# A change to a kernel

A Trainium2 kernel in raw Bass. Each change is traced through the code before it is run; then its result is given, and at the end why.

## The inputs

The reference program's inputs, by name, type and shape:

~~~text
L0_attn_x: float32 [8, 1024, 256]
L0_attn_W_in: float32 [256, 512]
L0_attn_b_in: float32 [512]
L0_attn_conv_w: float32 [256, 1, 4]
L0_attn_conv_b: float32 [256]
L0_attn_W_bc: float32 [256, 32]
L0_attn_b_bc: float32 [32]
L0_attn_W_dt: float32 [256, 256]
L0_attn_b_dt: float32 [256]
L0_attn_A_log: float32 [256, 16]
L0_attn_D: float32 [256]
L0_attn_W_out: float32 [256, 256]
L0_attn_b_out: float32 [256]
L0_attn_ln_g: float32 [256]
L0_attn_ln_b: float32 [256]
L0_ffn_gate_w: float32 [256, 8]
L0_ffn_w1: float32 [8, 256, 512]
L0_ffn_b1: float32 [8, 512]
L0_ffn_ln1_g: float32 [8, 512]
L0_ffn_ln1_b: float32 [8, 512]
L0_ffn_w2: float32 [8, 512, 256]
L0_ffn_b2: float32 [8, 256]
L0_ffn_ln_g: float32 [256]
L0_ffn_ln_b: float32 [256]
~~~

## The kernel

This version passes the check below. Parts that the changes do not touch are left out, as marked.

~~~python
import numpy as np
import concourse.bass as bass
from concourse import mybir
from contextlib import ExitStack, contextmanager
ALU = mybir.AluOpType
ACT = mybir.ActivationFunctionType
AX = mybir.AxisListType
F32 = mybir.dt.float32
BF16 = mybir.dt.bfloat16
I32 = mybir.dt.int32
BATCH, SEQ, DIM, STATE, TAPS = 8, 1024, 256, 16, 4
EXPERTS, HIDDEN = 8, 512
P = 128
EPS = 1e-5
KD = DIM // P
KH = HIDDEN // P
TOKENS = BATCH * SEQ
TILES = TOKENS // P
CHUNK = 512
TPC = CHUNK // P
CHUNKS = TOKENS // CHUNK
PAIRS = STATE // 2
SORTED = 2 * TILES + EXPERTS
LAG = 2
FFN_TURNS = SORTED + LAG
MAMBA_TURNS = CHUNKS * PAIRS
LOADED = FFN_TURNS + 2
GROUP = 8
TURNS = TILES // GROUP
PARTS = 3
BC = 2 * STATE
TASKS = ["ssm0", "ssm1", "gate0", "bc", "dt0", "dt1", "gate1", None]
OUT_TURNS = [3, 4]
CONV_TURN = TASKS.index("ssm1") + 1
DT_TAKEN = TASKS.index("dt1") + 1
CONSTS = 21
class Chain:
    def __init__(self, eng, sem):
        self.eng, self.sem, self.base, self.n = eng, sem, 0, 0
    def mark(self, ins):
        ins.then_inc(self.sem, 1)
        self.n += 1
    def wait(self):
        self.eng.wait_ge(self.sem, self.base + self.n)
    @contextmanager
    def turn(self, i, turns, per_turn):
        base, n = self.base, self.n
        self.base, self.n = base + n + i * per_turn, 0
        yield
        assert self.n == per_turn, (self.n, per_turn)
        self.base, self.n = base, n + turns * per_turn
def build_program(nc, x, W_in, b_in, conv_w, conv_b, W_bc, b_bc, W_dt, b_dt, A_log, D_skip, W_out, b_out,
# ... lines 53 to 55 left out
    xnT_d = nc.dram_tensor("xnT_d", [CHUNKS + 2, P, KD * CHUNK], F32).ap()
    sorted_x = nc.dram_tensor("sorted_x", [LOADED * P, DIM], F32).ap()
    sorted_y = nc.dram_tensor("sorted_y", [FFN_TURNS * P, DIM], F32).ap()
    mamba_d = nc.dram_tensor("mamba_d", [TOKENS + CHUNK, DIM], F32).ap()
    b1_parts_d = nc.dram_tensor("b1_parts_d", [PARTS, EXPERTS * HIDDEN], BF16).ap()
    b2_parts_d = nc.dram_tensor("b2_parts_d", [PARTS, EXPERTS * DIM], BF16).ap()
    ctx = ExitStack()
    with ctx:
        def sb(name, shape, dt=F32):
            return ctx.enter_context(nc.sbuf_tensor(name, shape, dt))
        def pb(name, shape):
            return ctx.enter_context(nc.psum_tensor(name, shape, F32))
        def sem(name):
            return ctx.enter_context(nc.semaphore(name))
# ... lines 70 to 84 left out
        b_bc_sb = sb("b_bc_sb", [PARTS * BC, 1])
        A_sb = sb("A_sb", [P, KD, STATE])
        D_sb = sb("D_sb", [P, KD])
        diagD = sb("diagD", [P, KD, P])
        ident = sb("ident", [P, P])
        before = sb("before", [P, P])
# ... lines 91 to 102 left out
            def __init__(self, tensor, size):
                self.tensor, self.size, self.at = tensor, size, 0
            def take(self, *shape):
                n = int(np.prod(shape))
                v = self.tensor[:, self.at:self.at + n]
                self.at += n
                assert self.at <= self.size, (self.at, self.size)
                if len(shape) == 2:
                    return v.rearrange("p (a b) -> p a b", a=shape[0])
                if len(shape) == 3:
                    return v.rearrange("p (a b c) -> p a b c", a=shape[0], b=shape[1])
                return v
# ... lines 115 to 119 left out
        h_sb = scan_area.take(2, KD, CHUNK)
        hC = scan_area.take(2, KD, CHUNK)
        xT_in = scan_area.take(KD, CHUNK)
        gate_silu = [scan_area.take(KD, CHUNK) for _ in range(2)]
# ... lines 124 to 154 left out
        place_f = early.take(TILES, 2)
        h_last = sb("h_last", [P, KD, STATE])
        xin = sb("xin", [P, DIM])
        ffn_xT = sb("ffn_xT", [P, KD, P])
        h_norm = sb("h_norm", [P, HIDDEN])
        h_T = sb("h_T", [P, KH, P])
# ... lines 161 to 175 left out
        psTr = [psH, psT]
        names = """gate_zero w_small w_mamba w_ffn w_end biases_in b_split b_split_out b_rows_in consts_pool zeros_ready
            zero_fill x_in ve_ready sqrt_ready xn_ready tr_ready T_copied logits_done xT_store0 xT_store1
            scores_ready exp_ready chosen_ready counts_ready placed scattered dve_chain A_exp diag_ready
            xT_loaded ssm_ready gate_ready xpad_free xpad_ready gate_raw gate_done conv_ready xc_ready bc_ready
            bc_taken dt_ready bcp_ready soft_taken soft_exp soft_ready dtx_ready seed_done repB_ready repC_ready
            B_copied exp_done dbx_done scan_done hC_done sum_done y_gated out_ready mo_copied mo_stored
            xin_loaded xin_T xT_copied h_ready bn_done var_ready ve_h rstd_ready norm_done hT_done gelu_done
            y_ready y_copied y_stored pool_consts
            ex_in0 ex_in1 ey_in0 ey_in1 e_chain e_var e_sqrt e_done0 e_done1 e_store0 e_store1""".split()
        S = {n: sem(n) for n in names}
        block = ctx.enter_context(nc.Block())
        def column(v, k):
            return v.rearrange("(k p o) -> k p o", p=P, o=1)[k]
        def everywhere(v):
            return v.rearrange("(a n) -> a n", a=1).to_broadcast([P, v.shape[0]])
# ... lines 192 to 209 left out
        W_SMALL, W_MAMBA = 16 * len(small_loads), 16 * len(mamba_loads)
        W_FFN = 16 * (len(w1_loads) + len(w2_loads) + len(rep_loads))
        @block.sync
        def _(sp):
# ... lines 214 to 230 left out
            for k in range(2):
                sp.dma_start(xnT_d[CHUNKS + k].rearrange("p (n d) -> p n d", d=DIM),
                             y_out[:, :].rearrange("p (a d) -> p a d", a=1).to_broadcast([P, KD * CHUNK // DIM, DIM])
                             ).then_inc(S["zero_fill"], 16)
# ... lines 235 to 247 left out
            def load_tile(t):
                sp.wait_ge(S["xin_T"], t)
                sp.dma_start(xin[:, :], sorted_x[bass.ds(t * P, P), :]).then_inc(S["xin_loaded"], 16)
            def store_tile(u):
                sp.wait_ge(S["y_copied"], u + 1)
                sp.dma_start(sorted_y[bass.ds(u * P, P), :], y_out[:, :]).then_inc(S["y_stored"], 16)
            def load_chunk(g):
                sp.dma_start(xT_in, xnT_d[bass.ds(g, 1)].rearrange("o p (k t) -> p (o k) t", k=KD)).then_inc(S["xT_loaded"], 16)
            def store_mamba(c):
                sp.wait_ge(S["mo_copied"], 2 * c + 2)
                sp.dma_start(mamba_d[bass.ds(c * CHUNK, CHUNK), :].rearrange("(q p) d -> p q d", p=P),
                             mo_stage[:, :].rearrange("p (q d) -> p q d", d=DIM)).then_inc(S["mo_stored"], 16)
# ... lines 260 to 266 left out
            with sp.Fori(0, BATCH) as b:
                for half in range(2):
                    for pr in range(PAIRS):
                        c = b * 2 + half
                        u = c * PAIRS + pr
                        load_tile(u + 2)
# ... lines 273 to 275 left out
                        if pr == TASKS.index("gate1"):
                            sp.wait_ge(S["gate_ready"], 2 * c + 4)
                            load_chunk(c + 2)
            store_mamba(CHUNKS)
            with sp.Fori(MAMBA_TURNS, FFN_TURNS) as u:
                load_tile(u + 2)
                store_tile(u)
            sp.wait_ge(S["xin_loaded"], 16 * LOADED)
            sp.wait_ge(S["xT_loaded"], 16 * (CHUNKS + 2))
            sp.wait_ge(S["mo_stored"], 16 * (CHUNKS + 1) + 16)
            sp.wait_ge(S["exp_done"], CHUNKS * STATE + 2)
            sp.wait_ge(S["dbx_done"], CHUNKS * STATE + 2 + 2)
            for dst, src in end_loads:
                sp.dma_start(dst, src).then_inc(S["w_end"], 16)
            with sp.Fori(0, TILES // 4) as j:
                for q in range(2):
                    t0 = (j * 2 + q) * (2 * P)
                    sp.wait_ge(S[f"e_done{q}"], j + 1)
                    sp.dma_start(ex[q], x[bass.ds(t0, 2 * P), :].rearrange("(n p) d -> p n d", p=P)).then_inc(S[f"ex_in{q}"], 16)
                    sp.dma_start(emo[q], mamba_d[bass.ds(t0 + CHUNK, 2 * P), :].rearrange("(n p) d -> p n d", p=P)).then_inc(S[f"ex_in{q}"], 16)
            sp.wait_ge(S["e_store0"], 16 * TILES // 4 + 16)
            sp.wait_ge(S["e_store1"], 16 * TILES // 4 + 16)
        @block.gpsimd
        def _(pool):
            pool.memset(y_out[:, :], 0.0).then_inc(S["zeros_ready"], 1)
            for k in range(2):
                pool.memset([ident, before][k][:, :], 0.0 if k == 0 else 1.0).then_inc(S["pool_consts"], 1)
            pool.memset(pick[:, :, :], 0.0).then_inc(S["pool_consts"], 1)
            pool.wait_ge(S["pool_consts"], 3)
            pool.affine_select(out=ident[:, :], in_=ident[:, :], compare_op=ALU.not_equal, fill=1.0, base=0,
                               pattern=[[-1, P]], channel_multiplier=1).then_inc(S["pool_consts"], 1)
            pool.affine_select(out=before[:, :], in_=before[:, :], compare_op=ALU.is_gt, fill=0.0, base=0,
                               pattern=[[1, P]], channel_multiplier=-1).then_inc(S["pool_consts"], 1)
            for r in range(PARTS):
                pool.wait_ge(S["pool_consts"], 5 + r)
                pool.affine_select(out=pick[:, :, :], in_=pick[:, :, :], compare_op=ALU.not_equal, fill=1.0,
                                   base=-BC * r, pattern=[[-1, BC], [0, P]], channel_multiplier=1
                                   ).then_inc(S["pool_consts"], 1)
            pool.memset(ones[:, :], 1.0).then_inc(S["pool_consts"], 1)
            pool.memset(ones_bf[:, :], 1.0).then_inc(S["pool_consts"], 1)
            pool.memset(eps_col[:, :], EPS).then_inc(S["pool_consts"], 1)
            pool.memset(half_neg[:, :], -0.5).then_inc(S["pool_consts"], 1)
            pool.memset(h_norm[:, :], 0.0).then_inc(S["pool_consts"], 1)
            pool.memset(h_T[:, :, :], 0.0).then_inc(S["pool_consts"], 1)
            pool.memset(ones_e, 1.0).then_inc(S["pool_consts"], 1)
            pool.memset(not_first, 1.0).then_inc(S["pool_consts"], 1)
            pool.memset(expert_of[:, 0:LAG], 0).then_inc(S["pool_consts"], 1)
            for v, step in ((iota_e[:, :], 1), (iota_tile[:, :], P), (slots, 1)):
                pool.iota(v, pattern=[[step, v.shape[1]]], base=0, channel_multiplier=0,
                          allow_small_or_imprecise_dtypes=True).then_inc(S["pool_consts"], 1)
            pool.wait_ge(S["pool_consts"], CONSTS - 1)
            pool.memset(not_first[:, :, 0:1], 0.0).then_inc(S["pool_consts"], 1)
            pool.wait_ge(S["zero_fill"], 16 * 6)
            pool.wait_ge(S["placed"], 1)
            for i in range(TILES):
                for k in range(2):
                    pool.indirect_dma_start(
                        out=sorted_x, out_offset=bass.IndirectOffsetOnAxis(ap=place[:, i, k:k + 1], axis=0),
                        in_=xn_all[:, i, :], in_offset=None).then_inc(S["scattered"], 16)
            pool.sem_inc(S["dbx_done"], 2)
            pool.memset(gate_silu[1], 0.0).then_inc(S["gate_zero"], 1)
            def inflow_of(s, n, k, g):
                pool.wait_ge(S["B_copied"], s + 1 + 1)
                pool.wait_ge(S["scan_done"], s + 1)
                if n == 0:
                    pool.wait_ge(S["dtx_ready"], g + 1)
                pool.tensor_tensor(inflow[:, k], dtx, B_rep[:, k].rearrange("p (a t) -> p a t", a=1).to_broadcast([P, KD, CHUNK]),
                                   ALU.mult).then_inc(S["dbx_done"], 1)
            def rstd_of(u):
                pool.wait_ge(S["var_ready"], u + 1)
                pool.tensor_tensor(hve[:, :], hmv[:, 1:2], eps_col[:, :], ALU.add).then_inc(S["ve_h"], 1)
                pool.wait_ge(S["ve_h"], u + 1)
                pool.tensor_tensor(hrs[:, :], hve[:, :], half_neg[:, :], ALU.pow).then_inc(S["rstd_ready"], 1)
            for k in range(2):
                inflow_of(k, k, k, 0)
            with pool.Fori(0, BATCH) as b:
                for half in range(2):
                    for pr in range(PAIRS):
                        c = b * 2 + half
                        s = c * STATE + pr * 2
                        inflow_of(s + 2, (pr * 2 + 2) % STATE, 0, c + 1)
                        rstd_of(c * PAIRS + pr)
                        inflow_of(s + 3, (pr * 2 + 3) % STATE, 1, c + 1)
            with pool.Fori(MAMBA_TURNS, FFN_TURNS) as u:
                rstd_of(u)
            pool.wait_ge(S["y_stored"], 16 * FFN_TURNS + 16)
            pool.wait_ge(S["mo_stored"], 16 * (CHUNKS + 1) + 16)
            pool.wait_ge(S["xT_loaded"], 16 * (CHUNKS + 2))
            pool.wait_ge(S["exp_done"], CHUNKS * STATE + 2)
            pool.wait_ge(S["dbx_done"], CHUNKS * STATE + 2 + 2)
            for u in range(TILES // 2):
                if u >= 2:
                    pool.wait_ge(S[f"e_done{u % 2}"], u // 2 + 1)
                for t in range(2):
                    for k, dst in enumerate((ey1, ey2)):
                        pool.indirect_dma_start(
                            out=dst[u % 2][:, t, :], out_offset=None, in_=sorted_y,
                            in_offset=bass.IndirectOffsetOnAxis(ap=place_y[:, 2 * u + t, k:k + 1], axis=0)
                        ).then_inc(S[f"ey_in{u % 2}"], 16)
        @block.scalar
        def _(act):
            act.sem_inc(S["B_copied"], 1)
            for name in ("xT_store0", "xT_store1", "e_store0", "e_store1"):
                act.sem_inc(S[name], 16)
            for dst, src in small_loads:
                act.dma_start(dst, src).then_inc(S["w_small"], 16)
            act.wait_ge(S["pool_consts"], CONSTS)
            with act.Fori(0, TURNS) as j:
                act.wait_ge(S["ve_ready"], j + 1)
                nc.scalar.activation(rstd[:, bass.ds(j * GROUP, GROUP)], mean_var[:, bass.ds(j * GROUP, GROUP), 1],
                                     ACT.Sqrt, bias=eps_col[:, 0:1]).then_inc(S["sqrt_ready"], 1)
                for q in range(GROUP):
                    half, t = q // TPC, q % TPC
                    if t == 0:
                        act.wait_ge(S[f"xT_store{half}"], j * 16 + 16)
                    act.wait_ge(S["tr_ready"], j * GROUP + q + 1 + 1)
                    nc.scalar.activation(stage_T[half][:, :, t, :], psTr[q % 2][:, 0:KD * P].rearrange("p (k t) -> p k t", k=KD),
                                         ACT.Copy).then_inc(S["T_copied"], 1)
                    if t == TPC - 1:
                        act.wait_ge(S["T_copied"], j * GROUP + q + 1)
                        act.dma_start(xnT_d[bass.ds(j * 2 + half, 1)].rearrange("o p n -> p (o n)"),
                                      stage_T[half].rearrange("p k t n -> p (k t n)")).then_inc(S[f"xT_store{half}"], 16)
            act.wait_ge(S["scores_ready"], 1)
            nc.scalar.activation(probs, scratch, ACT.Exp).then_inc(S["exp_ready"], 1)
            act.wait_ge(S["w_small"], W_SMALL)
            nc.scalar.activation(A_sb[:, :, :], A_sb[:, :, :], ACT.Exp).then_inc(S["A_exp"], 1)
            act.wait_ge(S["A_exp"], 1)
            nc.scalar.activation(A_sb[:, :, :], A_sb[:, :, :], ACT.Copy, scale=-1.0).then_inc(S["A_exp"], 1)
            act.wait_ge(S["A_exp"], 2)
            act.sem_inc(S["gelu_done"], 1)
            act.wait_ge(S["gate_zero"], 1)
            act.sem_inc(S["gate_done"], 1)
            def copy_B(s, k):
                act.wait_ge(S["repB_ready"], s + 1)
                act.wait_ge(S["dbx_done"], s + 1)
                nc.scalar.activation(B_rep[:, k], psB[:, :], ACT.Copy).then_inc(S["B_copied"], 1)
            def decay_of(s, n, k, g, par):
                if n == 0:
                    act.wait_ge(S["dtx_ready"], g + 1)
                act.wait_ge(S["scan_done"], s + 1)
                for hd in range(KD):
                    e = nc.scalar.activation(decay[:, k, hd], dt_sb[par][:, hd], ACT.Exp, scale=A_sb[:, hd, n:n + 1])
                e.then_inc(S["exp_done"], 1)
            def copy_xT(t):
                act.wait_ge(S["xin_T"], t + 1)
                nc.scalar.activation(ffn_xT[:, :, :], psX[:, 0:KD * P].rearrange("p (k t) -> p k t", k=KD), ACT.Copy
                                     ).then_inc(S["xT_copied"], 1)
            def copy_y(u):
                act.wait_ge(S["y_ready"], u + 1)
                act.wait_ge(S["y_stored"], u * 16 + 16)
                nc.scalar.activation(y_out[:, :], psX[:, 0:DIM], ACT.Copy).then_inc(S["y_copied"], 1)
            def gelu(u):
                e = act.value_load(expert_of[0:1, bass.ds(u - 1 + LAG, 1)], min_val=0, max_val=EXPERTS - 1)
                act.wait_ge(S["hT_done"], u + 1)
                for k in range(KH):
                    a = nc.scalar.activation(h_T[:, k, :], psT[:, k * P:(k + 1) * P], ACT.Gelu,
                                             scale=g1_T[:, bass.ds(e * KH + k, 1)], bias=be1_T[:, bass.ds(e * KH + k, 1)])
                a.then_inc(S["gelu_done"], 1)
            def take(name, g, par):
                hd = int(name[-1]) if name[-1].isdigit() else 0
                if name[:3] == "ssm":
                    act.wait_ge(S["ssm_ready"], 2 * g + hd + 1)
                    act.wait_ge(S["xpad_free"], g + 1)
                    nc.scalar.activation(xpad[:, hd, TAPS - 1:], psX[:, :], ACT.Identity,
                                         bias=b_in_sb[:, hd:hd + 1]).then_inc(S["xpad_ready"], 1)
                elif name[:4] == "gate":
                    act.wait_ge(S["gate_ready"], 2 * g + hd + 1)
                    nc.scalar.activation(gate_silu[par][:, hd], psX[:, :], ACT.Identity,
                                         bias=b_in_sb[:, KD + hd:KD + hd + 1]).then_inc(S["gate_raw"], 1)
                elif name[:2] == "dt":
                    act.wait_ge(S["dt_ready"], 2 * g + hd + 1)
                    nc.scalar.activation(mid[:, hd], psX[:, :], ACT.Abs, bias=b_dt_sb[:, hd:hd + 1])
                    nc.scalar.activation(dt_sb[par][:, hd], psX[:, :], ACT.Relu, bias=b_dt_sb[:, hd:hd + 1]
                                         ).then_inc(S["soft_taken"], 1)
            def conv_silu(g):
                act.wait_ge(S["conv_ready"], g + 1)
                nc.scalar.activation(x_conv, mid, ACT.Silu).then_inc(S["xc_ready"], 1)
            def gate_silu_of(g, par):
                act.wait_ge(S["gate_raw"], 2 * g + 2)
                nc.scalar.activation(gate_silu[par], gate_silu[par], ACT.Silu).then_inc(S["gate_done"], 1)
            def soft_exp(g):
                act.wait_ge(S["soft_taken"], 2 * g + 2)
                nc.scalar.activation(mid, mid, ACT.Exp, scale=-1.0).then_inc(S["soft_exp"], 1)
            def soft_ln(g):
                act.wait_ge(S["soft_exp"], g + 1)
                nc.scalar.activation(mid, mid, ACT.Ln, bias=1.0).then_inc(S["soft_ready"], 1)
            def copy_mo(c, o):
                act.wait_ge(S["out_ready"], 2 * c + o + 1)
                if o == 0:
                    act.wait_ge(S["mo_stored"], c * 16 + 16)
                nc.scalar.activation(mo_stage[:, o * CHUNK:(o + 1) * CHUNK], psT[:, :], ACT.Copy).then_inc(S["mo_copied"], 1)
            for name in ("ssm0", "ssm1", "gate0", "gate1"):
                take(name, 0, 0)
            conv_silu(0)
            gate_silu_of(0, 0)
            take("dt0", 0, 0)
            take("dt1", 0, 0)
            soft_exp(0)
            soft_ln(0)
            for k in range(2):
                copy_B(k, k)
                decay_of(k, k, k, 0, 0)
            copy_xT(0)
            with act.Fori(0, BATCH) as b:
                for half in range(2):
                    for pr in range(PAIRS):
                        c = b * 2 + half
                        u = c * PAIRS + pr
                        s = c * STATE + pr * 2
                        g, ahead = c + 1, 1 - half
                        state = [(pr * 2 + 2 + k) % STATE for k in range(2)]
                        par = half if pr < PAIRS - 1 else ahead
                        if pr > 0:
                            if TASKS[pr - 1] == "gate0":
                                act.wait_ge(S["y_gated"], g)
                            if TASKS[pr - 1] is not None:
                                take(TASKS[pr - 1], g, ahead)
                            if pr - 1 in OUT_TURNS:
                                copy_mo(c, OUT_TURNS.index(pr - 1))
                        copy_B(s + 2, 0)
                        copy_y(u)
                        decay_of(s + 2, state[0], 0, g, par)
                        copy_xT(u + 1)
                        if pr == DT_TAKEN:
                            soft_exp(g)
                            soft_ln(g)
                        gelu(u)
                        if pr == CONV_TURN:
                            act.wait_ge(S["seed_done"], g + 1)
                            conv_silu(g)
                        if pr == PAIRS - 1:
                            gate_silu_of(g, ahead)
                        copy_B(s + 3, 1)
                        decay_of(s + 3, state[1], 1, g, par)
            for o in range(2):
                copy_mo(CHUNKS, o)
            with act.Fori(MAMBA_TURNS, FFN_TURNS) as u:
                copy_y(u)
                copy_xT(u + 1)
                gelu(u)
            with act.Fori(0, TILES // 4) as j:
                for q in range(2):
                    act.wait_ge(S["e_var"], j * 2 + q + 1)
                    nc.scalar.activation(ers[q], emv[q][:, :, :, 1], ACT.Sqrt, bias=eps_col[:, 0:1]).then_inc(S["e_sqrt"], 1)
                    act.wait_ge(S[f"e_done{q}"], j + 1 + 1)
                    act.dma_start(out[bass.ds((j * 2 + q) * (2 * P), 2 * P), :].rearrange("(n p) d -> p n d", p=P), eo[q]
                                  ).then_inc(S[f"e_store{q}"], 16)
        @block.tensor
        def _(pe):
            for name, ahead in (("tr_ready", 1), ("sum_done", 2)):
                pe.sem_inc(S[name], ahead)
            pe.wait_ge(S["pool_consts"], CONSTS)
            pe.wait_ge(S["w_small"], W_SMALL)
            def logits_of(j, q):
                t = j * GROUP + q
                pe.wait_ge(S["T_copied"], t + 1)
                for k in range(KD):
                    m = nc.tensor.matmul(psX[:, bass.ds(t * EXPERTS, EXPERTS)], stage_T[q // TPC][:, k, q % TPC, :],
                                         gate_sb[:, k, :], start=(k == 0), stop=(k == KD - 1))
                m.then_inc(S["logits_done"], 1)
            with pe.Fori(0, TURNS) as j:
                for q in range(GROUP):
                    pe.wait_ge(S["xn_ready"], j * GROUP + q + 1)
                    if q >= 2:
                        pe.wait_ge(S["T_copied"], j * GROUP + q - 1)
                    for k in range(KD):
                        m = nc.tensor.transpose(psTr[q % 2][:, k * P:(k + 1) * P],
                                                xn_turn[:, q, k * P:(k + 1) * P],
                                                ident[:, :])
                    m.then_inc(S["tr_ready"], 1)
                    if q >= 1:
                        logits_of(j, q - 1)
                logits_of(j, GROUP - 1)
            pe.wait_ge(S["chosen_ready"], 1)
            nc.tensor.matmul(psY[:, 0:CHUNK], before[:, :], scratch.rearrange("p t e -> p (t e)"), start=True, stop=True)
            nc.tensor.matmul(psY[:, CHUNK:], ones[:, :], scratch.rearrange("p t e -> p (t e)"), start=True, stop=True
                             ).then_inc(S["counts_ready"], 1)
            pe.wait_ge(S["w_mamba"], W_MAMBA)
            pe.wait_ge(S["w_ffn"], W_FFN)
            pe.wait_ge(S["b_rows_in"], 32)
            pe.wait_ge(S["diag_ready"], KD)
            def transpose_x(t):
                pe.wait_ge(S["xin_loaded"], 16 * (t + 1))
                for k in range(KD):
                    m = nc.tensor.transpose(psX[:, k * P:(k + 1) * P], xin[:, k * P:(k + 1) * P], ident[:, :])
                m.then_inc(S["xin_T"], 1)
            def transpose_h(u):
                pe.wait_ge(S["norm_done"], u + 1)
                pe.wait_ge(S["gelu_done"], u + 1)
                for k in range(KH):
                    m = nc.tensor.transpose(psT[:, k * P:(k + 1) * P], h_norm[:, k * P:(k + 1) * P], ident[:, :])
                m.then_inc(S["hT_done"], 1)
            def up(t):
                e = pe.value_load(expert_of[0:1, bass.ds(t + LAG, 1)], min_val=0, max_val=EXPERTS - 1)
                pe.wait_ge(S["xT_copied"], t + 1)
                pe.wait_ge(S["norm_done"], t + 1)
                for k in range(KD):
                    nc.tensor.matmul(psH[:, :], ffn_xT[:, k, :], w1_sb[:, bass.ds(e, 1), k, :].rearrange("p o h -> p (o h)"),
                                     start=(k == 0), stop=False)
                nc.tensor.matmul(psH[:, :], ones_bf[:, :], b1_rows[:, bass.ds(e, 1), :].rearrange("p o h -> p (o h)"),
                                 start=False, stop=True).then_inc(S["h_ready"], 1)
            def down(u, taken=None, g=None):
                e = pe.value_load(expert_of[0:1, bass.ds(u, 1)], min_val=0, max_val=EXPERTS - 1)
                if taken is not None:
                    wait_taken(taken, g)
                pe.wait_ge(S["xT_copied"], u + 1)
                pe.wait_ge(S["gelu_done"], u + 1)
                for k in range(KH):
                    nc.tensor.matmul(psX[:, 0:DIM], h_T[:, k, :], w2_sb[:, bass.ds(e, 1), k, :].rearrange("p o d -> p (o d)"),
                                     start=(k == 0), stop=False)
                nc.tensor.matmul(psX[:, 0:DIM], ones_bf[:, :], b2_rows[:, bass.ds(e, 1), :].rearrange("p o d -> p (o d)"),
                                 start=False, stop=True).then_inc(S["y_ready"], 1)
            def spread_B(s, n, par, g):
                if n == 0:
                    pe.wait_ge(S["bcp_ready"], g + 1)
                pe.wait_ge(S["B_copied"], s + 1)
                nc.tensor.matmul(psB[:, :], pick[:, n, :], bc_parts[par], start=True, stop=True).then_inc(S["repB_ready"], 1)
            def spread_C(s, n, k, par):
                pe.wait_ge(S["hC_done"], s + 1)
                nc.tensor.matmul(psC[:, k * CHUNK:(k + 1) * CHUNK], pick[:, n + STATE, :], bc_parts[par],
                                 start=True, stop=True).then_inc(S["repC_ready"], 1)
            def add_up(s, k):
                pe.wait_ge(S["hC_done"], s + 2 + 1)
                for hd in range(KD):
                    m = nc.tensor.matmul(psY[:, hd * CHUNK:(hd + 1) * CHUNK], ident[:, :], hC[:, k, hd],
                                         start=False, stop=True, skip_group_check=True)
                m.then_inc(S["sum_done"], 1)
            def seed():
                for hd in range(KD):
                    m = nc.tensor.matmul(psY[:, hd * CHUNK:(hd + 1) * CHUNK], diagD[:, hd, :], x_conv[:, hd], start=True, stop=True)
                m.then_inc(S["seed_done"], 1)
            def project(dst, weights, src, done):
                for k in range(KD):
                    m = nc.tensor.matmul(dst, weights[k], src[:, k], start=(k == 0), stop=(k == KD - 1))
                m.then_inc(S[done], 1)
            def task(name, g):
                hd = int(name[-1]) if name[-1].isdigit() else 0
                if name[:3] == "ssm":
                    pe.wait_ge(S["xT_loaded"], 16 * (g + 1))
                    project(psX[:, :], [W_in_sb[:, k, hd * P:(hd + 1) * P] for k in range(KD)], xT_in, "ssm_ready")
                elif name[:4] == "gate":
                    project(psX[:, :], [W_in_sb[:, k, DIM + hd * P:DIM + (hd + 1) * P] for k in range(KD)], xT_in, "gate_ready")
                elif name == "bc":
                    pe.wait_ge(S["xc_ready"], g + 1)
                    project(psX[0:PARTS * BC, :], [W_bc_sb[:, k, :, :].rearrange("p r n -> p (r n)") for k in range(KD)],
                            x_conv, "bc_ready")
                elif name[:2] == "dt":
                    project(psX[:, :], [W_dt_sb[:, k, hd * P:(hd + 1) * P] for k in range(KD)], x_conv, "dt_ready")
            def wait_taken(name, g):
                sem_of, count = {"ssm0": ("xpad_ready", 2 * g + 1), "ssm1": ("xpad_ready", 2 * g + 2),
                                 "gate0": ("gate_raw", 2 * g + 1), "gate1": ("gate_raw", 2 * g + 2),
                                 "bc": ("bc_taken", g + 1),
                                 "dt0": ("soft_taken", 2 * g + 1), "dt1": ("soft_taken", 2 * g + 2)}[name]
                pe.wait_ge(S[sem_of], count)
            def out_half(o):
                for q in range(2):
                    for k in range(KD):
                        at = (o * 2 + q) * P
                        m = nc.tensor.matmul(psT[:, q * DIM:(q + 1) * DIM], gated[:, k, at:at + P], W_out_sb[:, k, :],
                                             start=(k == 0), stop=(k == KD - 1))
                m.then_inc(S["out_ready"], 1)
            order = ["ssm0", "ssm1", "gate0", "gate1", "bc", "dt0", "dt1"]
            for at, name in enumerate(order):
                if at:
                    wait_taken(order[at - 1], 0)
                task(name, 0)
            wait_taken("dt1", 0)
            seed()
            for k in range(2):
                spread_B(k, k, 0, 0)
                spread_C(k, k, k, 0)
            transpose_x(0)
            up(0)
            with pe.Fori(0, BATCH) as b:
                for half in range(2):
                    for pr in range(PAIRS):
                        c = b * 2 + half
                        u = c * PAIRS + pr
                        s = c * STATE + pr * 2
                        g, ahead = c + 1, 1 - half
                        state = [(pr * 2 + 2 + k) % STATE for k in range(2)]
                        par = half if pr < PAIRS - 1 else ahead
                        spread_B(s + 2, state[0], par, g)
                        if pr - 1 in OUT_TURNS:
                            pe.wait_ge(S["mo_copied"], 2 * c + OUT_TURNS.index(pr - 1) + 1)
                        transpose_h(u)
                        down(u, TASKS[pr - 1] if pr > 0 else None, g)
                        if pr == 0:
                            pe.wait_ge(S["y_gated"], c + 1)
                            seed()
                        add_up(s, 0)
                        spread_C(s + 2, state[0], 0, par)
                        spread_B(s + 3, state[1], par, g)
                        pe.wait_ge(S["y_copied"], u + 1)
                        transpose_x(u + 1)
                        up(u + 1)
                        if TASKS[pr] is not None:
                            task(TASKS[pr], g)
                        if pr in OUT_TURNS:
                            pe.wait_ge(S["gelu_done"], u + 1 + 1)
                            out_half(OUT_TURNS.index(pr))
                        add_up(s + 1, 1)
                        spread_C(s + 3, state[1], 1, par)
            pe.wait_ge(S["y_gated"], CHUNKS + 1)
            pe.wait_ge(S["gelu_done"], MAMBA_TURNS + 1)
            for o in range(2):
                if o == 1:
                    pe.wait_ge(S["mo_copied"], 2 * CHUNKS + 1)
                out_half(o)
            pe.wait_ge(S["mo_copied"], 2 * CHUNKS + 2)
            with pe.Fori(MAMBA_TURNS, FFN_TURNS) as u:
                transpose_h(u)
                down(u)
                pe.wait_ge(S["y_copied"], u + 1)
                transpose_x(u + 1)
                up(u + 1)
        @block.vector
        def _(dve):
            V = nc.vector
            chain = Chain(dve, S["dve_chain"])
            one = lambda v, shape: v.to_broadcast(shape)
            def hold():
                V.memset(held[:, :], 0.0)
            for name, ahead in (("norm_done", 1), ("scan_done", 2), ("hC_done", 2), ("e_done0", 1), ("e_done1", 1)):
                dve.sem_inc(S[name], ahead)
            dve.wait_ge(S["biases_in"], 32)
            for r in range(PARTS):
                V.tensor_copy(bsplit_bf[:, r, :], bsplit[:, :]).then_inc(S["b_split"], 1)
                dve.wait_ge(S["b_split"], 2 * r + 1)
                if r < PARTS - 1:
                    V.tensor_tensor(bsplit[:, :], bsplit[:, :], bsplit_bf[:, r, :], ALU.subtract).then_inc(S["b_split"], 1)
                    dve.wait_ge(S["b_split"], 2 * r + 2)
            with dve.Fori(0, TURNS) as j:
                with chain.turn(j, TURNS, 2 * GROUP + 1):
                    dve.wait_ge(S["x_in"], 16 * (j + 1) + 16)
                    for q in range(GROUP):
                        chain.mark(V.bn_stats(stats[:, q, :], xn_all[:, bass.ds(j * GROUP + q, 1), :].rearrange("p o d -> p (o d)")))
                    chain.wait()
                    hold()
                    for q in range(GROUP):
                        chain.mark(V.bn_aggr(turn_mv[:, q, :], stats[:, q, :]))
                    chain.wait()
                    V.tensor_copy(mean_var[:, bass.ds(j * GROUP, GROUP), :], turn_mv[:, :, :]).then_inc(S["ve_ready"], 1)
                    dve.wait_ge(S["sqrt_ready"], j + 1)
                    r8 = rstd[:, bass.ds(j * GROUP, GROUP)]
                    chain.mark(V.reciprocal(r8, r8))
                    chain.wait()
                    for q in range(GROUP):
                        t = bass.ds(j * GROUP + q, 1)
                        v = xn_all[:, t, :].rearrange("p o d -> p (o d)")
                        if q == 0:
                            dve.wait_ge(S["tr_ready"], j * GROUP + 1)
                        V.tensor_scalar(xn_turn[:, q, :], v, mean_var[:, t, 0], rstd[:, t], ALU.subtract, ALU.mult
                                        ).then_inc(S["xn_ready"], 1)
                    for q in range(GROUP):
                        t = bass.ds(j * GROUP + q, 1)
                        v = xn_all[:, t, :].rearrange("p o d -> p (o d)")
                        V.tensor_scalar(v, v, mean_var[:, t, 0], rstd[:, t], ALU.subtract, ALU.mult)
            def step(ins):
                chain.mark(ins)
                chain.wait()
# ... lines 737 to 748 left out
            def choose(top, best):
                step(V.tensor_reduce(best[:, :], probs, AX.X, ALU.max))
                step(V.tensor_tensor(scratch, probs, per_tile(best), ALU.is_ge))
                step(V.tensor_scalar(scratch, scratch, -float(EXPERTS), None, ALU.mult))
                step(V.tensor_tensor(scratch, scratch, per_expert(iota_e), ALU.add))
                step(V.tensor_reduce(t3[:, :], scratch, AX.X, ALU.min))
                step(V.tensor_tensor(top, scratch, per_tile(t3), ALU.is_equal))
# ... lines 756 to 798 left out
            prep.base, prep.n = chain.base, chain.n
            def scan_of(s, n, k, half):
                dve.wait_ge(S["exp_done"], s + 1)
                dve.wait_ge(S["dbx_done"], s + 2 + 1)
                for hd in range(KD):
                    start = 0.0 if half == 0 else h_last[:, hd, n:n + 1]
                    a = V.tensor_tensor_scan(h_sb[:, k, hd], decay[:, k, hd], inflow[:, k, hd], start, ALU.mult, ALU.add)
                a.then_inc(S["scan_done"], 1)
            def times_C(s, n, k, half):
                dve.wait_ge(S["scan_done"], s + 2 + 1)
                if half == 0:
                    V.tensor_copy(h_last[:, :, n:n + 1], h_sb[:, k, :, CHUNK - 1:])
                dve.wait_ge(S["repC_ready"], s + 1)
                dve.wait_ge(S["sum_done"], s + 1)
                V.tensor_tensor(hC[:, k], h_sb[:, k], psC[:, k * CHUNK:(k + 1) * CHUNK].rearrange("p (a t) -> p a t", a=1)
                                .to_broadcast([P, KD, CHUNK]), ALU.mult).then_inc(S["hC_done"], 1)
            def hidden_stats(u):
                dve.wait_ge(S["h_ready"], u + 1)
                V.bn_stats(hstats[:, :], psH[:, :]).then_inc(S["bn_done"], 1)
                dve.wait_ge(S["bn_done"], u + 1)
            def hidden_aggregate():
                V.bn_aggr(hmv[:, :], hstats[:, :]).then_inc(S["var_ready"], 1)
            def hidden_norm(u):
                dve.wait_ge(S["rstd_ready"], u + 1)
                dve.wait_ge(S["hT_done"], u + 1)
                V.tensor_scalar(h_norm[:, :], psH[:, :], hmv[:, 0:1], hrs[:, 0:1], ALU.subtract, ALU.mult
                                ).then_inc(S["norm_done"], 1)
            def pad_left(zero):
                if zero:
                    V.memset(xpad[:, :, 0:TAPS - 1], 0.0).then_inc(S["xpad_free"], 1)
                else:
                    V.tensor_copy(xpad[:, :, 0:TAPS - 1], xpad[:, :, CHUNK:]).then_inc(S["xpad_free"], 1)
            def convolve(g, hd):
                dve.wait_ge(S["xpad_ready"], 2 * g + hd + 1)
                for t in range(TAPS):
# ... lines 834 to 841 left out
                    else:
                        prep.mark(a)
            def split_bc(g, par):
                parts = bc_parts[par]
                dve.wait_ge(S["bc_ready"], g + 1)
                V.tensor_scalar(bc_f, psX[0:PARTS * BC, :], b_bc_sb[:, 0:1], None, ALU.add).then_inc(S["bc_taken"], 1)
# ... lines 848 to 855 left out
                V.tensor_tensor(parts[2 * BC:, :], bc_f[2 * BC:, :], bc_mid[2 * BC:, :], ALU.subtract).then_inc(S["bcp_ready"], 1)
            def finish_dt(g, par):
                dve.wait_ge(S["soft_ready"], g + 1)
                prep.mark(V.tensor_tensor(dt_sb[par], dt_sb[par], mid, ALU.add))
                prep.wait()
                dve.wait_ge(S["dbx_done"], g * STATE + 2)
                V.tensor_tensor(dtx, dt_sb[par], x_conv, ALU.mult).then_inc(S["dtx_ready"], 1)
            def gate(c, par):
                dve.wait_ge(S["sum_done"], c * STATE + 2)
                dve.wait_ge(S["gate_done"], c + 1)
                V.tensor_tensor(gated, psY[:, :].rearrange("p (a t) -> p a t", a=KD), gate_silu[par], ALU.mult
                                ).then_inc(S["y_gated"], 1)
            pad_left(True)
# ... lines 869 to 873 left out
            PER_CHUNK = KD * TAPS - 1 + 4 + 1
            with dve.Fori(0, BATCH) as b:
                with prep.turn(b, BATCH, 2 * PER_CHUNK):
                    for half in range(2):
                        for pr in range(PAIRS):
                            c = b * 2 + half
                            u = c * PAIRS + pr
                            s = c * STATE + pr * 2
                            g, ahead = c + 1, 1 - half
                            scan_of(s, pr * 2, 0, half)
                            hidden_stats(u)
                            times_C(s, pr * 2, 0, half)
                            hidden_aggregate()
                            if pr == 0:
                                gate(c, ahead)
                                pad_left(ahead == 0)
                            if pr in (CONV_TURN - 1, CONV_TURN):
                                convolve(g, pr - CONV_TURN + 1)
                            if pr == TASKS.index("bc") + 1:
                                split_bc(g, ahead)
                            if pr == DT_TAKEN + 1:
                                finish_dt(g, ahead)
                            scan_of(s + 1, pr * 2 + 1, 1, half)
                            hidden_norm(u)
                            times_C(s + 1, pr * 2 + 1, 1, half)
            gate(CHUNKS, 1)
            with dve.Fori(MAMBA_TURNS, FFN_TURNS) as u:
                hidden_stats(u)
# ... lines 902 to 908 left out
            PER_PAIR = 16
# ... lines 910 to 953 left out
_INS = ['L0_attn_x', 'L0_attn_W_in', 'L0_attn_b_in', 'L0_attn_conv_w', 'L0_attn_conv_b', 'L0_attn_W_bc', 'L0_attn_b_bc',
# ... lines 955 to 957 left out
def kernel(**inputs):
# ... lines 959 to 964 left out
    for name in _INS:
        a = _np.ascontiguousarray(inputs[name])
        arrays[name] = a
        args.append(nc.dram_tensor(name, a.shape, _mybir.dt.from_np(a.dtype), kind="ExternalInput").ap())
    args.append(nc.dram_tensor("out", (BATCH, SEQ, DIM), F32, kind="ExternalOutput").ap())
# ... lines 970 to 973 left out
~~~

## The check

Each version is built for the chip and then run in the instruction-level simulator with its race detector on. The run must end, and the outputs must be finite and agree with the reference within bounds. A version can fail by a data race, a semaphore race, a deadlock, NaN or inf, wrong values, a read of memory that it has not written, or a refusal by the build. The simulator fills memory that was never written with NaN and refuses most reads of bytes that still belong to an earlier tile.

## Change 1, to the kernel above

~~~diff
--- before.py
+++ after.py
@@ -334,6 +334,7 @@
                         in_=xn_all[:, i, :], in_offset=None).then_inc(S["scattered"], 16)
             pool.sem_inc(S["dbx_done"], 2)
             pool.memset(gate_silu[1], 0.0).then_inc(S["gate_zero"], 1)
+            pool.memset(hC[:, 1], 0.0).then_inc(S["gate_zero"], 1)
             def inflow_of(s, n, k, g):
                 pool.wait_ge(S["B_copied"], s + 1 + 1)
                 pool.wait_ge(S["scan_done"], s + 1)
@@ -403,7 +404,7 @@
             nc.scalar.activation(A_sb[:, :, :], A_sb[:, :, :], ACT.Copy, scale=-1.0).then_inc(S["A_exp"], 1)
             act.wait_ge(S["A_exp"], 2)
             act.sem_inc(S["gelu_done"], 1)
-            act.wait_ge(S["gate_zero"], 1)
+            act.wait_ge(S["gate_zero"], 2)
             act.sem_inc(S["gate_done"], 1)
             def copy_B(s, k):
                 act.wait_ge(S["repB_ready"], s + 1)
@@ -493,9 +494,6 @@
                             if pr - 1 in OUT_TURNS:
                                 copy_mo(c, OUT_TURNS.index(pr - 1))
                         copy_B(s + 2, 0)
-                        copy_y(u)
-                        decay_of(s + 2, state[0], 0, g, par)
-                        copy_xT(u + 1)
                         if pr == DT_TAKEN:
                             soft_exp(g)
                             soft_ln(g)
@@ -505,7 +503,10 @@
                             conv_silu(g)
                         if pr == PAIRS - 1:
                             gate_silu_of(g, ahead)
+                        copy_y(u)
                         copy_B(s + 3, 1)
+                        copy_xT(u + 1)
+                        decay_of(s + 2, state[0], 0, g, par)
                         decay_of(s + 3, state[1], 1, g, par)
             for o in range(2):
                 copy_mo(CHUNKS, o)
@@ -522,7 +523,7 @@
                                   ).then_inc(S[f"e_store{q}"], 16)
         @block.tensor
         def _(pe):
-            for name, ahead in (("tr_ready", 1), ("sum_done", 2)):
+            for name, ahead in (("tr_ready", 1), ("sum_done", 1)):
                 pe.sem_inc(S[name], ahead)
             pe.wait_ge(S["pool_consts"], CONSTS)
             pe.wait_ge(S["w_small"], W_SMALL)
@@ -641,9 +642,9 @@
                 task(name, 0)
             wait_taken("dt1", 0)
             seed()
-            for k in range(2):
-                spread_B(k, k, 0, 0)
-                spread_C(k, k, k, 0)
+            spread_B(0, 0, 0, 0)
+            spread_C(0, 0, 0, 0)
+            spread_B(1, 1, 0, 0)
             transpose_x(0)
             up(0)
             with pe.Fori(0, BATCH) as b:
@@ -660,12 +661,14 @@
                             pe.wait_ge(S["mo_copied"], 2 * c + OUT_TURNS.index(pr - 1) + 1)
                         transpose_h(u)
                         down(u, TASKS[pr - 1] if pr > 0 else None, g)
+                        add_up(s - 1, 1)
+                        spread_C(s + 1, pr * 2 + 1, 1, half)
+                        spread_B(s + 3, state[1], par, g)
                         if pr == 0:
                             pe.wait_ge(S["y_gated"], c + 1)
                             seed()
                         add_up(s, 0)
                         spread_C(s + 2, state[0], 0, par)
-                        spread_B(s + 3, state[1], par, g)
                         pe.wait_ge(S["y_copied"], u + 1)
                         transpose_x(u + 1)
                         up(u + 1)
@@ -674,8 +677,7 @@
                         if pr in OUT_TURNS:
                             pe.wait_ge(S["gelu_done"], u + 1 + 1)
                             out_half(OUT_TURNS.index(pr))
-                        add_up(s + 1, 1)
-                        spread_C(s + 3, state[1], 1, par)
+            add_up(CHUNKS * STATE - 1, 1)
             pe.wait_ge(S["y_gated"], CHUNKS + 1)
             pe.wait_ge(S["gelu_done"], MAMBA_TURNS + 1)
             for o in range(2):
~~~

### Trace

1. The hunks, in order.
 - gpsimd: a second memset, `hC[:, 1]` in `scan_area`, with a second `gate_zero` increment.
 - scalar prologue: the `gate_zero` wait goes from 1 to 2.
 - scalar loop, first part: `copy_y(u)`, `decay_of(s + 2, ...)` and `copy_xT(u + 1)` leave their place after `copy_B(s + 2, 0)`.
 - scalar loop, second part: `copy_y(u)` goes before `copy_B(s + 3, 1)`; `copy_xT(u + 1)` and the first decay go after it. `gelu`, `conv_silu`, `soft_exp` and `gate_silu_of` now precede them.
 - tensor: `sum_done` starts at 1 instead of 2.
 - tensor prologue: `spread_C(1, 1, 1, 0)` goes.
 - tensor loop: `add_up(s - 1, 1)`, `spread_C(s + 1, pr * 2 + 1, 1, half)` and `spread_B(s + 3, ...)` follow `down`; the old calls at the end go.
 - tensor tail: `add_up(CHUNKS * STATE - 1, 1)` is added.

2. `hC[:, 1]` memset. In the first trip `add_up(-1, 1)` waits for `hC_done` 2, which the vector engine's head start of 2 gives, then reads `hC[:, 1]`. Is it written before? The scalar engine waits for `gate_zero` 2 and only afterwards runs `copy_xT(0)`; `down(0)` waits for `xT_copied` 1, and `add_up(-1, 1)` follows `down(0)` on the tensor queue. The zeros are there. Whether `hC` shares bytes with the early areas is in left-out lines, so nothing is concluded about that.

3. `sum_done` counts. It starts at 1; `add_up(-1)` makes 2, and `add_up(s)` makes s + 3 as before. `gate(0, 1)` waits for 2, hence for `add_up(-1)`. `times_C(0)` waits for 1, the head start; `times_C(1)` waits for 2; a middle `times_C(20)` waits for 21, reached by `add_up(18)`, the last reader of `hC[:, 0]`. The last gate waits for 16 * 16 + 2 = 258: 1 + 256 loop calls (-1 to 254) + ... the loop has two calls in each of 128 turns, 256 in all, and the tail call makes 258. The count agrees.

4. psY across a chunk change. At pr 0 the queue holds `add_up(s - 1, 1)`, the `y_gated` wait for c + 1, then `seed()`. The gate waits for `c * STATE + 2`, reached by that `add_up`. So state 15 is added before the gate reads and the new seed overwrites. In the first trip the zero tile is added to the prologue seed, and the real seed is laid down again afterwards. Nothing is lost.

5. `spread_C`. The order is 0, then 1 and 2 in turn 0, 3 and 4 in turn 1, up to 256. `repC_ready` reaches s + 1 for state s in order. `spread_C(s + 1)` waits for `hC_done` s + 2, which `times_C(s - 1)` gives; that was the previous reader of that half of psC. For pr 7 it uses n = 15 and `bc_parts[half]`, the current chunk; `spread_C(s + 2)` uses n = 0 and `ahead`, after `spread_B` waited for `bcp_ready` g + 1. State and parity match.

6. Could the new order deadlock? Turn 0: `spread_B(2)` needs `B_copied` 3, from the prologue `copy_B(1)`. `copy_B(2)` needs `repB_ready` 3 and `dbx_done` 3, from `inflow_of(0)`. `gelu(0)` needs `hT_done` 1 from `transpose_h(0)`. `copy_y(0)` needs `down(0)`, whose `xT_copied` 1 came from the prologue. `copy_B(3)` needs `spread_B(3)`, which stands behind `add_up(-1)` and `spread_C(1)`, both wanting `hC_done` 2. `copy_xT(1)` needs `transpose_x(1)`, behind `y_copied` 1, which `copy_y(0)` gives first. `transpose_x(1)` also stands behind the gate and `add_up(0)`, which need scan 0 and decay 0 from the prologue. `decay_of(2)` needs `scan_done` 3, from scan 0. A middle turn has the same shape, with the take of task pr - 1 ahead of `down`'s `wait_taken`. In turn 127 the same waits are met by turn 126. No cycle appears.

7. What the moved scalar calls had ordered. `copy_y(u)` held `act.wait_ge(S["y_ready"], u + 1)`, so everything after it on the scalar queue followed completion of `down(u)`. In the old order `gelu(u)` came after it. Now `gelu(u)` comes first, and its only wait is `act.wait_ge(S["hT_done"], u + 1)`. Does anything else keep `gelu(u)` behind `down(u)`?

8. The buffer in question is `h_T`, one copy. `down(u)` reads `h_T[:, k, :]` for k 0 to 3, after waiting for `gelu_done` u + 1, that is, for `gelu(u - 1)` (or the head start at u = 0). `gelu(u)` writes `h_T[:, k, :]` for the same k. On the tensor queue `transpose_h(u)` precedes `down(u)`, so `hT_done` u + 1 fires before `down(u)` has run.

9. Turn 0 with numbers: `transpose_h(0)` makes `hT_done` 1. The scalar engine, past `copy_B(2, 0)`, meets that wait and writes the first slice of `h_T`. The tensor engine then performs `down(0)`: it needs `xT_copied` 1 and `gelu_done` 1, both already met, and reads all four slices. No increment of `down(0)` is awaited by the scalar engine until `copy_y(0)`, after the gelu. In the other direction `down(0)` needs only the earlier `gelu_done` value, not 2.

10. Other waits between: `copy_B(s + 2, 0)` waits for `repB_ready` s + 3, from a matmul ahead of `transpose_h(u)`, and `dbx_done` s + 3, from the previous turn's inflow. `take(TASKS[pr - 1])`, the `y_gated` wait ahead of the take of gate0, and `copy_mo` wait on work of earlier turns, on the tensor, vector and sync queues. At pr 6 `soft_exp` and `soft_ln` wait on scalar work. None implies `down(u)`. In turn 60 (pr 4) the same holds: `hT_done` 61 is met, `gelu(60)` writes, and `down(60)` reads under `gelu_done` 61. The engines have separate instruction streams and meet only through semaphores, as the Trainium skill states in its architecture overview. The read and the write are unordered.

11. Remaining places. `copy_y(u)` still holds the wait for `y_stored`. Moving `soft_exp` ahead of the decay leaves `mid` guarded by `soft_taken`, and the decay at pr 7 with n = 0 still waits for `dtx_ready`. `conv_silu` keeps its `seed_done` wait. The tail loop still runs `copy_y`, `copy_xT`, `gelu` in the old order, so the fault is confined to the 128 mixed turns. `split_bc` and `convolve` are partly left out and do not bear on `h_T`.

12. Weighing: the counts, the psY handover and the cycle check close. The write-after-read on `h_T` stands in every turn of the mixed loop from turn 0, whatever the timing. Wrong FFN values could follow where gelu overtakes the matmuls, but the detector should meet the unordered pair first. The forecast is a data race on `h_T` between `gelu(u)` on the scalar engine and `down(u)` on the tensor engine.

Verdict before the run: it fails with a data race (chance of passing: 4 in 100).

### Result

The version failed with a data race.

~~~text
RaceCondition: Single-core race (core 0)
WRITE(h_T) without proper synchronization with prior op READ(h_T) which is PE instruction #288, but this WRITE is only synchronized with PE instructions through #287.
Prior Instruction I-3500 :  PE Matmult out=[dt.float32@psX_set:[[512, 128], [1, 256]]] in=[dt.float32@w2_sb_set:R[PE_tmp_3498][[8192, 128], [1, 256]], dt.float32@h_T_set:[[512, 128], [1, 128]]] start_tensor_calc=True stop_tensor_calc=False tile_size=(128, 128) tile_position=(0, 0) 
Current Instruction I-1837 : ACT Activation out=[dt.float32@h_T_set:[[512, 128], [1, 128]]] in=[dt.float32@psT_set:[[512, 128], [1, 128]], dt.float32@be1_T_set:R[Activation_tmp_1833][[32, 128], [1, 1]], dt.float32@g1_T_set:R[Activation_tmp_1835][[32, 128], [1, 1]], 0] func=ActivationFunctionType.Gelu 
~~~

## Trying a fix

Steps 7 to 9 found it: I-1837 is `gelu(u)` writing `h_T`; I-3500 is the k = 0 matmul of `down(u)`, PE #288, while the write's waits cover PE only through #287. `gelu(u)` needs `y_ready` u + 1 itself, which keeps the changed order of `copy_y`.

~~~diff
--- before.py
+++ after.py
@@ -429,4 +429,5 @@
                 e = act.value_load(expert_of[0:1, bass.ds(u - 1 + LAG, 1)], min_val=0, max_val=EXPERTS - 1)
                 act.wait_ge(S["hT_done"], u + 1)
+                act.wait_ge(S["y_ready"], u + 1)
                 for k in range(KH):
                     a = nc.scalar.activation(h_T[:, k, :], psT[:, k * P:(k + 1) * P], ACT.Gelu,
~~~

`y_ready` u + 1 is raised by the last matmul of `down(u)`, so all its reads of `h_T` are over before `gelu(u)` writes. `down(u)` needs `gelu_done` u + 1, from `gelu(u - 1)`, `xT_copied` u + 1 and the take already ahead on the scalar queue, so no cycle forms. In the tail the wait is already met by `copy_y`. The `hC` and `sum_done` counts close; an overlap in left-out lines is the remaining risk. Chance of passing: 90 in 100.

The patched version passed the check.

The pass confirms that the `y_ready` wait closes the race on `h_T` and that the check meets no second fault; the patched version was not run on a chip. It cures the fault. What it gives up is the overlap of `gelu(u)` with `down(u)`, which the passing kernel did not have either. One point of the try needs correcting: not every take that `down(u)` waits for is on the scalar queue. At pr 4 it waits for `bc_taken`, which `split_bc` raises on the vector engine. The waits printed ahead of that increment are met by work of earlier turns or by earlier instructions of the vector engine itself, and never by `gelu(u)`, so they form no cycle either. The printed code shows no other place to mend.

## Why change 1 failed

The rule comes from the code: a write on one engine into a buffer that another engine reads must be ordered after those reads, by its own wait, by an earlier wait on its queue or through a chain of waits. In the passing kernel `copy_y(u)` stood ahead of `gelu(u)` on the scalar queue, and its `y_ready` wait protected `h_T`. The Trainium skill's TensorE page says that matmuls complete in program order, so the increment on the last matmul of `down(u)` covers all four reads.

A chip could be harmed (not run): `down` may be held at `wait_taken("bc", g)` on the vector engine while gelu replaces `h_T`.

The trace in hindsight. Steps 7 to 9 decided it, and they hold. Recounted: `sum_done` 1 + 256 + 1 = 258, `spread_C` up to 256, 128 mixed turns, turn 60 at pr 4. Step 2 left open whether `hC` shares bytes with the early areas, in left-out lines; the patched version keeps that memset and passes, so the check found no fault there. The same pass bears out, in the simulator, the deadlock search of step 6 and the psY handover of step 4. The trace named no second fault, and the run showed none.

To carry over. When a call is moved later on an engine's queue, list its waits and check which later reads and writes on that queue had relied on them; here a single-buffered tile lost its write-after-read order when `copy_y(u)` moved behind `gelu(u)`.
